# A change to a kernel

A Trainium2 kernel in raw Bass. Each change is traced through the code before it is run; then its result is given, and at the end why.

## The inputs

The reference program's inputs, by name, type and shape:

~~~text
x: float32 [64, 64, 512]
itok_B_0_6: int32 [64]
itok_B_1_198: int32 [64]
cond_1: float32 [64, 1]
itok_B_0_7: int32 [64]
L0_cond_W: float32 [512, 512]
L0_cond_A: float32 [8, 16, 512]
L0_cond_Bm: float32 [8, 512, 16]
L0_cond_scalings: float32 [8]
L1_cond_weights: float32 [200, 64, 64]
L2_cond_Wq: float32 [512, 512]
L2_cond_Wk: float32 [512, 512]
L2_cond_Wv: float32 [512, 512]
L2_cond_Wo: float32 [512, 512]
L3_cond_weights: float32 [8, 64, 64]
~~~

## The kernel

This version passes the check below. Parts that the changes do not touch are left out, as marked.

~~~python
import math
from contextlib import ExitStack
import concourse.bass as bass
from concourse import mybir
F32 = mybir.dt.float32
F32R = mybir.dt.float32r
I32 = mybir.dt.int32
ALU = mybir.AluOpType
ACT = mybir.ActivationFunctionType
AX = mybir.AxisListType
P = 128
SEQS, S, D = 64, 64, 512
NC = D // P
TILES = 2
PT = TILES * P
PAIRS = SEQS * S // PT
PSEQ = PT // S
SEQT = P // S
HEADS, HD = 16, 32
JG = P // HD
HG = 2
# ... lines 22 to 25 left out
NW = 5
W0, WQ, WK, WV, WO = range(NW)
OUT, MIX, SC = (0, 1), (2, 3), (4, 5, 6, 7)
X1T, Q, AT = SC[0:2], (OUT[0], MIX[0]), (OUT[1], MIX[1])
SQ = 32
BLOCKS = PT // SQ
DOWN = OUT[1]
def cond_resid_kernel(nc, x, idx0, idx1, cond, idx3, W, A, Bm, scal, w1, Wq, Wk, Wv, Wo, w3, out):
    x_v = x.rearrange("(i t b) s d -> i (b s) t d", t=TILES, b=SEQT)
    x_blocks = x.rearrange("(i q) (h j) (g n) -> i g j (q h) n", q=PSEQ, j=SQ, g=JG)
# ... lines 36 to 38 left out
    x1_blocks = x1_rows.rearrange("i t (h j) (g n) -> i g j (t h) n", j=SQ, g=JG)
    with ExitStack() as ctx:
        def sb(name, shape, dt=F32):
            return ctx.enter_context(nc.sbuf_tensor(name, shape, dt))
        def sem(name):
            return ctx.enter_context(nc.semaphore(name))
# ... lines 45 to 51 left out
        own_rows = sb("own_rows", [PSEQ * RANK, PSEQ])
        own_half = sb("own_half", [PSEQ * RANK, SEQT])
# ... lines 54 to 57 left out
        idx0_first = sb("idx0_first", [1, PSEQ])
# ... lines 59 to 64 left out
        chosen = sb("chosen", [P, PSEQ])
        beta = sb("beta", [P, SEQS])
        w_hi = sb("w_hi", [P, NW, NC, D], F32R)
        w_lo = sb("w_lo", [P, NW, NC, D], F32R)
# ... lines 69 to 74 stand in the diff
        xT_lo = sb("xT_lo", [P, NC, PT], F32R)
        a_sel = sb("a_sel", [P, NC, PSEQ * RANK])
        b_sel = sb("b_sel", [3 * SEQT * RANK, TILES, D], F32R)
        xa_low = sb("xa_low", [PSEQ * RANK, P])
        xa_sum = sb("xa_sum", [PSEQ * RANK, P])
        xa = sb("xa", [PSEQ * RANK, P])
        xa_hi = sb("xa_hi", [PSEQ * RANK, P], F32R)
# ... lines 82 to 86 left out
        x1T = sb("x1T", [P, NC, PT])
        x1T_hi = sb("x1T_hi", [P, NC, PT], F32R)
        x1T_lo = sb("x1T_lo", [P, NC, PT], F32R)
        qkT = sb("qkT", [P, 2, NC, PT])
# ... lines 91 to 93 left out
        probs = sb("probs", [P, HG, HEADS * S])
        row_max = sb("row_max", [P, HG, HEADS])
        row_sum = sb("row_sum", [P, HG, HEADS])
        row_inv = sb("row_inv", [P, HG, HEADS])
        probsT = sb("probsT", [P, HG, HEADS * S])
        attnT_hi = sb("attnT_hi", [P, NC, PT], F32R)
        attnT_lo = sb("attnT_lo", [P, NC, PT], F32R)
        x2_y = sb("x2_y", [P, 2, TILES, D])
        x2 = x2_y[:, 0]
        y = x2_y[:, 1]
        x_first = x2_y[:, 1]
# ... lines 105 to 111 left out
        xa_first = x2_y[:, 0, 0, 0:PT]
        xa_first_hi = attnT_hi[:, 0, :]
        xa_first_lo = attnT_lo[:, 0, :]
        def as_stage(ap, pattern):
            return ap.rearrange(pattern, d=D)
# ... lines 117 to 124 stand in the diff
        idx0_loaded = sem("idx0_loaded")
        cond_loaded = sem("cond_loaded")
        idx0_cast = sem("idx0_cast")
# ... lines 128 to 135 left out
        xa_first_split = sem("xa_first_split")
# ... lines 137 to 140 left out
        w_loaded = [sem(f"w_loaded{k}") for k in range(NW)]
# ... lines 142 to 149 left out
        consts_step = sem("consts_step")
        diag_added = sem("diag_added")
        turned = sem("turned")
# ... lines 153 to 158 stand in the diff
        x1_first_mm = sem("x1_first_mm")
        x1_mm = sem("x1_mm")
        x1T_mm = sem("x1T_mm")
        k_mm = sem("k_mm")
# ... lines 163 to 175 left out
        xa_summed = sem("xa_summed")
# ... lines 177 to 188 left out
        x1_hi_done = sem("x1_hi_done")
        x1_split = sem("x1_split")
        k_copied_act = sem("k_copied_act")
        k_copied_dve = sem("k_copied_dve")
# ... lines 193 to 200 left out
        probs_done = [sem(f"probs_done{g}") for g in range(HG)]
# ... lines 202 to 206 left out
        x2_added = sem("x2_added")
        y_copied_act = sem("y_copied_act")
        y_copied_dve = sem("y_copied_dve")
# ... lines 210 to 217 stand in the diff
            return bank[ring[g]]
        def heads(ap):
            return ap.rearrange("p (h k) -> p h k", k=S)
        def tok(t):
            return slice(t * P, (t + 1) * P)
        def half(b):
            return slice(b * 64, (b + 1) * 64)
        def key_columns(m, t, r):
            at = (m // 2 * TILES + t) * P + r * S
            return slice(at, at + S)
# ... lines 228 to 236 stand in the diff
        def every_fourth(ap, c):
            return ap.rearrange("q (p c) -> q c p", c=NC)[:, c, :]
        def in_rows_of_b(ap):
# ... lines 240 to 244 left out
        def parted(i):
            return isinstance(i, int)
        def out_banks(i):
            return OUT if after(i, 1) else MIX
# ... lines 249 to 258 stand in the diff
            step(0)
            with engine.Fori(1, LAST_ALIKE + 1) as i:
# ... lines 261 to 264 left out
        def _(sp):
            sp.sem_inc(y_stored, 1)
            def pair_indices(row, rows, i):
                return [sp.value_load(row[0:1, bass.ds(i * PSEQ + n, 1)], min_val=0, max_val=rows - 1)
                        for n in range(PSEQ)]
            def gather(dst, table, at, arrived, moved, which=range(PSEQ)):
                for n in which:
                    t, b = divmod(n, SEQT)
                    sp.dma_start(dst[half(b ^ t if moved else b), t, :],
                                 table[bass.ds(at[n], 1), :, :].rearrange("a c e -> (a c) e")).then_inc(arrived, 16)
            def gather_b(at):
                for n in range(PSEQ):
# ... lines 277 to 281 left out
            def load_x(i):
                for g in range(JG):
                    sp.dma_start(x_in[g * SQ:(g + 1) * SQ], x_blocks[i, g] if isinstance(i, int)
# ... lines 285 to 288 left out
            def store_first_x1():
                sp.wait_ge(x1_first_copied_act, 1)
                sp.wait_ge(x1_first_copied_dve, 1)
                for g in range(JG):
                    rows = slice(g * SQ, (g + 1) * SQ)
                    sp.dma_start(x1_rows[0, :, rows, :].rearrange("t p d -> p t d"), x1_first[rows]).then_inc(x1_stored, 16)
            def store_x1(i):
                sp.wait_ge(x1_copied, SEQT * i)
                for g in range(JG):
                    sp.dma_start(x1_blocks[i, g] if isinstance(i, int)
                                 else x1_blocks[bass.ds(i, 1), g].rearrange("a j b n -> (a j) b n"),
                                 x1_in[g * SQ:(g + 1) * SQ]).then_inc(x1_stored, 16)
            def load_x1_rows(i):
                if after(i, -1):
                    sp.wait_ge(x2_added, TILES * i)
                else:
                    sp.wait_ge(x1_stored, 16 * JG)
# ... lines 306 to 323 left out
            sp.wait_ge(turned_lo, GROUP_B + 1)
# ... lines 325 to 345 left out
            def step(i):
# ... lines 347 to 357 left out
                if after(i, 1):
                    at3 = pair_indices(idx3_row, w3.shape[0], i + 1)
                    sp.wait_ge(w3_ready, i + 1)
                    gather(w3_in, w3, at3, w3_loaded, True, range(PSEQ - 1))
                    sp.wait_ge(x1_stored, 16 * JG * (i + 2))
                    gather(w3_in, w3, at3, w3_loaded, True, range(PSEQ - 1, PSEQ))
# ... lines 364 to 371 left out
        def _(pe):
            def turn(g, pieces, ordered=None):
                earlier = [n for n in range(g) if ring[n] == ring[g]]
                if earlier:
                    pe.wait_ge(turned_lo, earlier[-1] + 1)
                to = in_chunks(bank_of_group(g)) if ordered is None else ordered(bank_of_group(g))
                turn_pieces(g, to, pieces, range(NC))
            def turn_pieces(g, to, pieces, which):
                for c in which:
                    last = nc.tensor.transpose(to[:, c, :], pieces[c], ident[:])
# ... lines 382 to 390 stand in the diff
                        pe.wait_ge(diag_added, 1)
                    else:
                        pe.wait_ge(w_loaded[k], 16)
                turn(GROUPS_OF[k][dc], pieces_of(k, dc))
            def turn_first_x():
                pe.wait_ge(x_first_loaded, 16)
                for t in range(TILES):
                    for c in range(NC):
                        last = nc.tensor.transpose(bank[SC[t]][:, c * P:(c + 1) * P],
                                                   every_fourth(x_first[:, t, :], c), ident[:])
# ... lines 401 to 411 left out
            def first_adapters_down():
                pe.wait_ge(turned_lo, GROUP_A + 1)
                pe.wait_ge(first_copied, TILES)
                for c in range(NC):
                    last = nc.tensor.matmul(bank[XA_FIRST][:, 0:PT], a_all[:, c, :], xT[:, c, :],
                                            start=(c == 0), stop=(c == NC - 1))
                last.then_inc(xa_mm, 1)
            def first_adapters_up():
                pe.wait_ge(turned_lo, GROUP_B + 1)
                pe.wait_ge(xa_first_split, 1)
# ... lines 422 to 438 left out
            def layer0_part(t, c):
                nc.tensor.matmul(bank[MIX[t]][:], xT_hi[:, c, tok(t)], w_hi[:, W0, c, :],
                                 start=(c == 0), stop=False)
                nc.tensor.matmul(bank[MIX[t]][:], xT_hi[:, c, tok(t)], w_lo[:, W0, c, :],
                                 start=False, stop=False)
                nc.tensor.matmul(bank[MIX[t]][:], xT_lo[:, c, tok(t)], w_hi[:, W0, c, :],
# ... lines 445 to 451 left out
            def adapters_up(i, t):
                if t == 0:
                    pe.wait_ge(b_loaded, 16 * 3 * PSEQ * i)
# ... lines 455 to 458 left out
            def mix(rows_of, w_own, out_banks, done):
                for t in range(TILES):
                    for r in range(SEQT):
                        nc.tensor.matmul(bank[out_banks[t]][half(r ^ t), :], w_own[half(r), t, :],
                                         rows_of[half(r), t, :], start=True, stop=True).then_inc(done, 1)
# ... lines 464 to 469 left out
            def layer1():
                for t in range(TILES):
                    for h in range(S // SQ):
                        for r in range(SEQT):
                            for g in range(JG):
                                at = (2 * t + h) * P
                                last = nc.tensor.matmul(
                                    bank[MIX[r]][g * SQ:(g + 1) * SQ, at:at + P], w1_own[half(r), t, h * SQ:(h + 1) * SQ],
                                    x0[half(r), t, g * P:(g + 1) * P], start=True, stop=True)
                last.then_inc(x1_mm, 1)
            def turn_first_x1(t):
                for c in range(NC):
                    last = nc.tensor.transpose(bank[X1T[t]][:, c * P:(c + 1) * P], every_fourth(x1_first[:, t, :], c),
                                               ident[:])
                last.then_inc(x1T_mm, 1)
            def project_T(w, out_banks, m, split=None):
                out_ap = bank[out_banks[m // 2]][:, (m % 2) * PT:(m % 2 + 1) * PT]
                cols = slice(m * P, (m + 1) * P)
                for c in range(NC):
                    nc.tensor.matmul(out_ap, w_hi[:, w, c, cols], x1T_hi[:, c, :], start=(c == 0), stop=False)
                    nc.tensor.matmul(out_ap, w_lo[:, w, c, cols], x1T_hi[:, c, :], start=False, stop=False)
                if split is not None:
                    pe.wait_ge(x1_split, split)
                for c in range(NC):
                    last = nc.tensor.matmul(out_ap, w_hi[:, w, c, cols], x1T_lo[:, c, :], start=False,
                                            stop=(c == NC - 1))
                return last
            def key_part(i, m):
# ... lines 498 to 505 stand in the diff
                if t == 1:
                    if after(i, -1):
                        pe.wait_ge(attn_split, SEQT * i)
                    else:
                        pe.wait_ge(xa_summed, 1)
                for c in range(NC):
                    if x0_of is not None and c == NC - 1:
                        layer1_ready(x0_of)
                    nc.tensor.matmul(bank[OUT[t]][:], x1T_hi[:, c, tok(t)], w_hi[:, WV, c, :],
                                     start=(c == 0), stop=False)
                    nc.tensor.matmul(bank[OUT[t]][:], x1T_hi[:, c, tok(t)], w_lo[:, WV, c, :],
                                     start=False, stop=False)
                    last = nc.tensor.matmul(bank[OUT[t]][:], x1T_lo[:, c, tok(t)], w_hi[:, WV, c, :],
                                            start=False, stop=(c == NC - 1))
                last.then_inc(v_mm, 1)
            def scores(i):
                for mm, k_copied in enumerate((k_copied_act, k_copied_dve)):
                    pe.wait_ge(k_copied, i + 1)
                    pe.wait_ge(q_scaled, 2 * i + mm + 1)
                    for t in range(TILES):
                        for r in range(SEQT):
                            for h in range(2):
                                for j in range(JG):
                                    m, rows = 2 * mm + h, slice(j * HD, (j + 1) * HD)
                                    last = nc.tensor.matmul(bank[SC[j]][half(h), key_columns(m, t, r)],
# ... lines 531 to 533 left out
            def turn_probs(i, g, pieces):
                for at in pieces:
                    n, c = divmod(at, NC)
                    last = nc.tensor.transpose(bank[SC[2 * g + n]][:, c * P:(c + 1) * P],
                                               probs[:, g, at * P:(at + 1) * P], ident[:])
                    if at % NC == NC - 1:
                        last.then_inc(pT_mm, 1)
            def pT_copied(i, groups):
                pe.wait_ge(pT_copied_act, HG * i + groups)
# ... lines 543 to 566 stand in the diff
                if after(i, 1):
                    pe.wait_ge(v_copied, TILES * (i + 1) + t + 1)
                    if t == 0:
# ... lines 570 to 573 left out
                if t == 1 and after(i, 3):
                    pe.wait_ge(xa_summed, i + 3)
                at = bank[out_banks(i)[t]]
                for c in range(NC):
                    nc.tensor.matmul(at[:], attnT_hi[:, c, tok(t)], w_hi[:, WO, c, :], start=(c == 0), stop=False)
                    nc.tensor.matmul(at[:], attnT_hi[:, c, tok(t)], w_lo[:, WO, c, :], start=False, stop=False)
# ... lines 580 to 583 left out
                for c in range(NC):
                    last = nc.tensor.matmul(at[:], attnT_lo[:, c, tok(t)], w_hi[:, WO, c, :],
                                            start=False, stop=(c == NC - 1))
                last.then_inc(x2_mm, 1)
            def layer3_ready(i):
                pe.wait_ge(w3_ready, i + 1)
                pe.wait_ge(x2_added, TILES * (i + 1))
            def layer3(i):
# ... lines 592 to 597 stand in the diff
                if not nxt:
                    last_step(i)
                    return
                layer0(i + 1)
                if not prev:
# ... lines 603 to 607 left out
                if prev and not nxt2:
# ... lines 609 to 612 left out
                if prev:
# ... lines 614 to 619 left out
                if nxt2:
                    pe.wait_ge(probs_done[1], i + 1)
                    turn_probs(i, 1, range(8))
# ... lines 623 to 661 stand in the diff
                    layer2_out(i - 1, t)
                pe.wait_ge(probs_done[0], i + 1)
                turn_probs(i, 0, range(8))
                pe.wait_ge(probs_done[1], i + 1)
                turn_probs(i, 1, range(8))
                layer3_ready(i - 1)
                layer3(i - 1)
                pT_copied(i, HG)
# ... lines 670 to 674 left out
            for c in range(NC):
                if c == NC - 1:
                    pe.wait_ge(first_copied, TILES)
                turn_part(W0, c)
            pe.wait_ge(a_loaded, 16)
            turn(GROUP_A, [every_fourth(a_nat, c) for c in range(NC)])
            pe.wait_ge(b_ordered, 1)
            turn(GROUP_B, [b_nat[:, c, :] for c in range(NC)], in_rows_of_b)
            for c in range(NC):
                pe.wait_ge(turned_lo, GROUPS_OF[W0][c] + 1)
# ... lines 685 to 688 left out
                else:
                    turn_part(WK, c - 1)
            first_adapters_up()
            turn_part(WK, 3)
            pe.wait_ge(w_loaded[WQ], 16)
            first_q = GROUPS_OF[WQ][0]
            turn_pieces(first_q, in_chunks(bank_of_group(first_q)), pieces_of(WQ, 0), range(NC - 1))
            layer1_ready(0)
            turn_pieces(first_q, in_chunks(bank_of_group(first_q)), pieces_of(WQ, 0), range(NC - 1, NC))
            first_layer1()
            for c in (1, 2):
                turn_part(WQ, c)
            pe.wait_ge(x1_first_copied_act, 1)
            pe.wait_ge(turned_lo, GROUPS_OF[WK][-1] + 1)
            turn_first_x1(0)
# ... lines 704 to 723 stand in the diff
            for t in range(TILES):
                layer2_out(PAIRS - 1, t)
            pe.wait_ge(w3_ready, PAIRS)
            pe.wait_ge(x2_added, TILES * (PAIRS - 1) + 1)
            for r in range(SEQT):
                nc.tensor.matmul(bank[MIX[0]][half(r), :], w3_own[half(r), 0, :], x2[half(r), 0, :],
# ... lines 730 to 732 left out
            for n, to in enumerate((MIX[1], OUT[0])):
                for r in range(SEQT):
                    nc.tensor.matmul(bank[to][half(1 - r), 0:HALF_D], w3_own[half(r), 1, :],
                                     x2[half(r), 1, n * HALF_D:(n + 1) * HALF_D], start=True, stop=True)\
                        .then_inc(y_mm, 1)
        @block.scalar
        def _(act):
            def copy(dst, src):
# ... lines 741 to 746 stand in the diff
                          Bm.rearrange("n (p c) r -> p n (c r)", c=NC)).then_inc(b_in_loaded, 16)
            def take_hi(g, dst, src=None):
                act.wait_ge(turned, g + 1)
                copy(dst, bank_of_group(g) if src is None else src).then_inc(turned_hi, 1)
            def x_hi(i):
# ... lines 752 to 754 left out
                copy(xT_hi[:], xT[:]).then_inc(xT_hi_done, 1)
            def select_a(i):
                if not (isinstance(i, int) and i == 0):
                    act.wait_ge(xa_mm, i)
                for n in range(PSEQ):
                    at = act.value_load(idx0_row[0:1, bass.ds(i * PSEQ + n, 1)], min_val=0, max_val=ADAPTERS - 1)
                    last = copy(a_sel[:, :, n * RANK:(n + 1) * RANK], a_all[:, :, bass.ds(at * RANK, RANK)])
                last.then_inc(a_ready, 1)
            def xa_low_part(i):
                act.wait_ge(xa_mm, i + 1)
                copy(xa_low[:], bank[DOWN][half(1), 0:P]).then_inc(xa_low_done, 1)
            def xa_hi_part(i):
                act.wait_ge(xa_scaled, i)
                copy(xa_hi[:], xa[:]).then_inc(xa_hi_done, 1)
                act.wait_ge(xa_hi_done, i)
                if not (isinstance(i, int) and i == 0):
                    act.wait_ge(x0_mm, TILES * i)
                n = SEQT * RANK
                for t in range(TILES):
                    for part in (0, 2):
                        last = copy(xa_parts[part * n:(part + 1) * n, t, :], xa_hi[t * n:(t + 1) * n, :])
                last.then_inc(xa_hi_placed, 1)
            def x0_copy(i):
                act.wait_ge(x0_mm, TILES * i + 1)
                copy(x0[:, 0, :], bank[MIX[0]]).then_inc(x0_copied_act, 1)
            def first_x1_copy():
                act.wait_ge(x1_first_mm, SEQT)
                copy(x1_first[:, 0, :], bank[MIX[0]]).then_inc(x1_first_copied_act, 1)
            def first_x1T_hi():
                for t in range(TILES):
                    act.wait_ge(x1T_mm, t + 1)
                    copy(x1T_hi[:, :, tok(t)], in_chunks(bank[X1T[t]])).then_inc(x1_hi_done, 1)
            def x1_copy(i):
                act.wait_ge(x1_stored, 16 * JG * i)
                act.wait_ge(x1_turned, PSEQ * i)
                for r in range(SEQT):
                    copy(own_blocks(r), bank[MIX[r]].rearrange("p (t n) -> p t n", t=TILES))\
                        .then_inc(x1_copied, 1)
            def x1T_hi_part(i):
                act.wait_ge(v_mm, TILES * i)
                for t in range(TILES):
                    act.wait_ge(x1_turned, PSEQ * (i - 1) + SEQT * (t + 1))
                    copy(x1T_hi[:, :, tok(t)], x1T[:, :, tok(t)]).then_inc(x1_hi_done, 1)
            def copy_k(i):
                act.wait_ge(k_mm, 2 * i + 1)
                copy(kT[:, 0:2, :], bank[MIX[0]].rearrange("p (m n) -> p m n", n=PT)).then_inc(k_copied_act, 1)
            def copy_v(i, t):
                act.wait_ge(v_mm, TILES * i + t + 1)
                copy(v[:, t, :], bank[OUT[t]]).then_inc(v_copied, 1)
            def exp(i, g):
                act.wait_ge(s_less_max, HG * i + g + 1)
                nc.scalar.activation(probs[:, g, :], probs[:, g, :], ACT.Exp).then_inc(exp_done, 1)
            def copy_pT(i, g):
                act.wait_ge(pT_mm, 2 * (HG * i + g) + 2)
                copy(probsT[:, g, BANK:2 * BANK], bank[SC[2 * g + 1]]).then_inc(pT_copied_act, 1)
            def copy_y(i):
                act.wait_ge(y_stored, 1 + 16 * i)
                act.wait_ge(y_mm, TILES * SEQT * i + SEQT)
                copy(y[:, 0, :], bank[y_banks(i)[0]]).then_inc(y_copied_act, 1)
            def step(i):
                prev, nxt, nxt2 = after(i, -1), after(i, 1), after(i, 2)
# ... lines 816 to 819 left out
                if prev:
# ... lines 821 to 827 left out
                if prev:
# ... lines 829 to 832 left out
                    if nxt2:
                        xa_hi_part(i + 2)
# ... lines 835 to 837 left out
                else:
                    copy_v(i, 1)
                    copy_pT(i, 0)
                    x1T_hi_part(i + 1)
# ... lines 842 to 852 stand in the diff
                    copy_k(i + 1)
                    copy_y(i - 1)
                act.wait_ge(av_mm, i + 1)
                for r in range(SEQT):
                    copy(attn_of(attnT_hi[:], r), attn_bank(r)).then_inc(attn_hi_done, 1)
            def last_step(i):
                for g in range(HG):
                    copy_pT(i, g)
                copy_y(i - 1)
# ... lines 862 to 867 stand in the diff
            for t in range(TILES):
                act.wait_ge(xT_mm, t + 1)
                copy(xT_hi[:, :, tok(t)], in_chunks(bank[SC[t]])).then_inc(first_hi_done, 1)
            load_w(WK, Wk)
            for t in range(TILES):
                act.wait_ge(first_lo_done, t + 1)
# ... lines 874 to 879 stand in the diff
            nc.scalar.activation(b_hi[:], bank_of_group(GROUP_B), ACT.Copy,
# ... lines 881 to 889 stand in the diff
            first_x1_copy()
            for c in (1, 2):
# ... lines 892 to 907 stand in the diff
            act.wait_ge(y_stored, 1 + 16 * (PAIRS - 1))
            act.wait_ge(y_mm, TILES * SEQT * (PAIRS - 1) + SEQT)
            copy(y[:, 0, :], bank[MIX[0]]).then_inc(y_copied_act, 1)
            act.wait_ge(y_mm, TILES * SEQT * (PAIRS - 1) + 3 * SEQT)
            copy(y[:, 1, HALF_D:D], bank[OUT[0]][:, 0:HALF_D]).then_inc(y_copied_act, 1)
        @block.vector
        def _(dve):
            def copy(dst, src):
                return nc.vector.tensor_copy(dst, src)
            def rest(dst, whole, hi):
                return nc.vector.tensor_tensor(dst, whole, hi.bitcast(F32), ALU.subtract)
            def take_lo(g, dst, hi, src=None):
                dve.wait_ge(turned_hi, g + 1)
                rest(dst, bank_of_group(g) if src is None else src, hi).then_inc(turned_lo, 1)
            def turn_x(i):
                dve.wait_ge(x_loaded, 16 * JG * i)
# ... lines 924 to 926 left out
                nc.vector.transpose(xT[:].rearrange("p c (b j) -> p b c j", j=SQ),
                                    x_in[:].rearrange("p b (e c) -> p b c e", c=NC)).then_inc(x_turned, 1)
            def x_lo(i):
                dve.wait_ge(xT_hi_done, i)
                rest(xT_lo[:], xT[:], xT_hi[:]).then_inc(xT_split, 1)
            def sum_xa(i):
                dve.wait_ge(xa_low_done, i)
                nc.vector.tensor_tensor(xa_sum[:], bank[DOWN][half(0), 0:P], xa_low[:], ALU.add)\
                    .then_inc(xa_summed, 1)
            def scale_xa(i):
                dve.wait_ge(xa_summed, i)
                nc.vector.tensor_tensor(
                    xa[:].rearrange("p (b s) -> p b s", s=S), xa_sum[:].rearrange("p (b s) -> p b s", s=S),
                    own_half[:].unsqueeze(2).to_broadcast([PSEQ * RANK, SEQT, S]), ALU.mult).then_inc(xa_scaled, 1)
            def xa_lo_part(i):
# ... lines 942 to 945 left out
                for t in range(TILES):
                    rows = slice(t * n, (t + 1) * n)
                    last = rest(xa_parts[n:2 * n, t, :], xa[rows, :], xa_hi[rows, :])
                last.then_inc(xa_lo_placed, 1)
            def x0_copy(i):
                dve.wait_ge(x0_mm, TILES * (i + 1))
                copy(x0[:, 1, :], bank[MIX[1]]).then_inc(x0_copied_dve, 1)
            def first_x1_copy():
                dve.wait_ge(x1_first_mm, TILES * SEQT)
                copy(x1_first[:, 1, :], bank[MIX[1]]).then_inc(x1_first_copied_dve, 1)
            def first_x1T_lo():
                for t in range(TILES):
                    dve.wait_ge(x1_hi_done, t + 1)
                    rest(x1T_lo[:, :, tok(t)], in_chunks(bank[X1T[t]]), x1T_hi[:, :, tok(t)]).then_inc(x1_split, 1)
            def turn_x1(i):
# ... lines 961 to 963 left out
                for t in range(TILES):
                    for r in range(SEQT):
                        nc.vector.transpose(
                            x1T[:, :, own_tokens(t, r ^ t)].rearrange("p c (b j) -> p b c j", j=SQ),
                            bank[MIX[r]][:, t * PT:(t + 1) * PT].rearrange("p (b e c) -> p b c e", b=S // SQ, c=NC))\
                            .then_inc(x1_turned, 1)
            def x1T_lo_part(i):
                dve.wait_ge(x1_hi_done, TILES * (i + 1))
                rest(x1T_lo[:], x1T[:], x1T_hi[:]).then_inc(x1_split, TILES)
            def copy_k(i):
                dve.wait_ge(k_mm, 2 * (i + 1))
                copy(kT[:, 2:4, :], bank[MIX[1]].rearrange("p (m n) -> p m n", n=PT)).then_inc(k_copied_dve, 1)
            def scale_q(i, halves=range(2)):
                for n in halves:
                    dve.wait_ge(q_mm, 2 * i + n + 1)
                    nc.vector.tensor_tensor(
                        qT[:, 2 * n:2 * n + 2, :].rearrange("p m (q s) -> p m q s", s=S),
                        bank[Q[n]].rearrange("p (m q s) -> p m q s", m=2, s=S),
                        beta[:, bass.ds(i * PSEQ, PSEQ)].unsqueeze(1).unsqueeze(3)
                        .to_broadcast([P, 2, PSEQ, S]), ALU.mult).then_inc(q_scaled, 1)
            def mask_and_max(i, g):
                dve.wait_ge(s_mm, i + 1)
                for n in range(2):
                    last = nc.vector.tensor_tensor(
                        heads(probs[:, g, n * BANK:(n + 1) * BANK]), heads(bank[SC[2 * g + n]]),
                        mask[:].unsqueeze(1).to_broadcast([P, HEADS // 2, S]), ALU.add)
                last.then_inc(s_masked, 1)
                dve.wait_ge(s_masked, HG * i + g + 1)
                nc.vector.tensor_reduce(row_max[:, g, :], heads(probs[:, g, :]), AX.X, ALU.max).then_inc(s_max, 1)
            def sums(i, g):
                dve.wait_ge(exp_done, HG * i + g + 1)
                nc.vector.tensor_reduce(row_sum[:, g, :], heads(probs[:, g, :]), AX.X, ALU.add).then_inc(sum_done, 1)
                dve.wait_ge(sum_done, HG * i + g + 1)
                nc.vector.reciprocal(row_inv[:, g, :], row_sum[:, g, :]).then_inc(inv_done, 1)
                if g == 1:
                    dve.wait_ge(inv_done, HG * i + g + 1)
# ... lines 1000 to 1002 left out
            def copy_y(i):
                dve.wait_ge(y_stored, 1 + 16 * i)
                dve.wait_ge(y_mm, TILES * SEQT * (i + 1))
                copy(y[:, 1, :], bank[y_banks(i)[1]]).then_inc(y_copied_dve, 1)
# ... lines 1007 to 1010 left out
            def copy_pT(i, g):
                dve.wait_ge(pT_mm, 2 * (HG * i + g) + 1)
                copy(probsT[:, g, 0:BANK], bank[SC[2 * g]]).then_inc(pT_copied_dve, 1)
            def step(i):
                prev, nxt, nxt2 = after(i, -1), after(i, 1), after(i, 2)
                for g in range(HG):
                    mask_and_max(i, g)
                if not prev:
                    turn_x(2)
                sums(i, 0)
                if not prev:
# ... lines 1022 to 1026 left out
                if prev:
# ... lines 1028 to 1037 left out
                else:
                    turn_x1(i + 1)
                    for g in range(HG):
                        copy_pT(i, g)
# ... lines 1042 to 1051 stand in the diff
                if after(i, 3):
                    turn_x(i + 3)
                if prev:
                    copy_k(i + 1)
                scale_q(i + 1, range(1))
                if not parted(i):
                    scale_q(i + 1, range(1, 2))
                if prev:
                    copy_y(i - 1)
                for r in range(SEQT):
                    dve.wait_ge(attn_hi_done, SEQT * i + r + 1)
                    rest(attn_of(attnT_lo[:], r), attn_bank(r), attn_of(attnT_hi[:], r)).then_inc(attn_split, 1)
                if parted(i):
                    scale_q(i + 1, range(1, 2))
            def last_step(i):
                for t in range(TILES):
                    add_x1(i - 1, t)
                for g in range(HG):
                    copy_pT(i, g)
                copy_y(i - 1)
                for t in range(TILES):
                    dve.wait_ge(av_mm, i + t + 1)
                    copy(last_attn(attnT_hi[:], t, 1), last_attn_bank(t, 1)).then_inc(last_hi_done, 1)
                    dve.wait_ge(attn_hi_done, SEQT * i + t + 1)
                    rest(last_attn(attnT_lo[:], t, 0), last_attn_bank(t, 0), last_attn(attnT_hi[:], t, 0))\
                        .then_inc(attn_split, 1)
# ... lines 1078 to 1083 stand in the diff
            dve.wait_ge(idx0_loaded, 16)
            copy(idx0_first[:], idx0_row[:, 0:PSEQ]).then_inc(idx0_cast, 1)
            for t in range(TILES):
                dve.wait_ge(first_hi_done, t + 1)
                rest(xT_lo[:, :, tok(t)], in_chunks(bank[SC[t]]), xT_hi[:, :, tok(t)]).then_inc(first_lo_done, 1)
            dve.wait_ge(ident_step, 2)
            dve.wait_ge(w_loaded[W0], 16)
# ... lines 1091 to 1102 left out
            nc.vector.tensor_tensor(chosen[:], bank[ROWS][:, SEQS + ADAPTERS:SEQS + ADAPTERS + PSEQ],
                                    adapter_of[:].to_broadcast([P, PSEQ]), ALU.is_equal).then_inc(chosen_ready, 1)
            take_matrix(W0)
            dve.wait_ge(turned_hi, GROUP_A + 1)
            copy(a_all[:, 2:4, :], in_chunks(bank_of_group(GROUP_A))[:, 2:4, :]).then_inc(turned_lo, 1)
            dve.wait_ge(turned_hi, GROUP_B + 1)
            nc.vector.scalar_tensor_tensor(b_lo[:], bank_of_group(GROUP_B), scal_rows[:, 0:1], b_hi[:].bitcast(F32),
                                           ALU.mult, ALU.subtract).then_inc(turned_lo, 1)
            dve.wait_ge(xa_mm, 1)
            dve.wait_ge(chosen_ready, 1)
            nc.vector.tensor_tensor(
                xa_first.rearrange("p (q s) -> p q s", s=S), bank[XA_FIRST][:, 0:PT].rearrange("p (q s) -> p q s", s=S),
                chosen[:].unsqueeze(2).to_broadcast([P, PSEQ, S]), ALU.mult).then_inc(xa_first_masked, 1)
            dve.wait_ge(xa_first_hi_done, 1)
# ... lines 1117 to 1122 stand in the diff
            first_x1_copy()
            for c in (1, 2):
                take_lo(GROUPS_OF[WQ][c], w_lo[:, WQ, c, :], w_hi[:, WQ, c, :])
            first_x1T_lo()
            take_lo(GROUPS_OF[WQ][3], w_lo[:, WQ, 3, :], w_hi[:, WQ, 3, :])
            def by_tile(ap, t, r):
                return ap.rearrange("p (i t r) -> p i t r", t=TILES, r=SEQT)[:, :, t, r]
            for t in range(TILES):
                for r in range(SEQT):
# ... lines 1132 to 1145 stand in the diff
            in_steps(dve, step)
            for t in range(TILES):
# ... lines 1148 to 1150 left out
            copy(y[:, 1, 0:HALF_D], bank[MIX[1]][:, 0:HALF_D]).then_inc(y_copied_dve, 1)
        @block.gpsimd
        def _(pool):
# ... lines 1154 to 1156 left out
            def build_w1(i):
# ... lines 1158 to 1161 left out
                pool.wait_ge(w1_loaded, 16 * (1 + PSEQ) + 16 * PSEQ * i)
                add_identity(w1_own, w1_in).then_inc(w1_ready, 1)
            def build_w3(i):
                if not (isinstance(i, int) and i == 0):
                    pool.wait_ge(y_mm, TILES * SEQT * i)
                pool.wait_ge(w3_loaded, 16 * (1 + PSEQ) + 16 * PSEQ * i)
# ... lines 1168 to 1171 left out
            def step(i):
                for g in range(HG):
                    pool.wait_ge(s_max, HG * i + g + 1)
                    with_rows(ALU.subtract, g, row_max, s_less_max)
                pool.wait_ge(inv_done, HG * i + 1)
# ... lines 1177 to 1191 left out
            nc.gpsimd.affine_select(out=own_rows[:], in_=own_rows[:], compare_op=ALU.is_ge, fill=0.0, base=0,
                                    pattern=[[-RANK, PSEQ]], channel_multiplier=1).then_inc(consts_step, 1)
# ... lines 1194 to 1199 left out
            nc.gpsimd.affine_select(out=own_rows[:], in_=own_rows[:], compare_op=ALU.is_ge, fill=0.0, base=RANK - 1,
                                    pattern=[[RANK, PSEQ]], channel_multiplier=-1).then_inc(consts_step, 1)
            pool.wait_ge(ident_step, 2)
            pool.wait_ge(consts_step, 8)
            for b in range(SEQT):
                nc.gpsimd.tensor_copy(mask[half(b), :], block_mask[half(b), half(b)]).then_inc(consts_step, 1)
                pool.wait_ge(consts_step, 9 + 2 * b)
                nc.gpsimd.tensor_copy(own[half(b), :], ident[half(b), half(b)]).then_inc(consts_step, 1)
                pool.wait_ge(consts_step, 10 + 2 * b)
            nc.gpsimd.tensor_tensor(own_half[:], own_rows[:, 0:SEQT], own_rows[:, SEQT:PSEQ], ALU.add)\
# ... lines 1210 to 1238 left out
~~~

## The check

Each version is built for the chip and then run in the instruction-level simulator with its race detector on. The run must end, and the outputs must be finite and agree with the reference within bounds. A version can fail by a data race, a semaphore race, a deadlock, NaN or inf, wrong values, a read of memory that it has not written, or a refusal by the build. The simulator fills memory that was never written with NaN and refuses most reads of bytes that still belong to an earlier tile. The race detector takes semaphore waits and drains, with what follows from them, as order. Queue order serves between TensorE's matmuls and transposes, except in the row-tile case below; on another engine it does not order a compute instruction's write after an earlier compute instruction's read, whatever the distance. It also counts as data races, when nothing orders them, two engines on one PSUM bank and 32-partition quadrant, reads included; two matmuls from different row tiles of one tiling mode into one bank and quadrant; and two Pool instructions in which different Q7 cores both read or both write the same 16 partitions, the cores being counted from each operand's start partition. A wait on an engine's compute instruction covers its earlier compute instructions. Most reads of SBUF or PSUM bytes last written under another tensor's name are refused, padding included.

## Change 1, to the kernel above

~~~diff
--- before.py
+++ after.py
@@ -69,6 +69,7 @@
         a_all = sb("a_all", [P, NC, P])
         b_hi = sb("b_hi", [P, D], F32R)
         b_lo = sb("b_lo", [P, D], F32R)
+        w_whole = sb("w_whole", [P, NC, NC, P])
         x_in = sb("x_in", [P, BLOCKS, P])
         xT = sb("xT", [P, NC, PT])
         xT_hi = sb("xT_hi", [P, NC, PT], F32R)
@@ -117,8 +118,8 @@
         stage = {W0: as_stage(probsT[:], "p t (c d) -> p (t c) d"),
                  WK: as_stage(probs[:], "p t (c d) -> p (t c) d"),
                  WQ: qkT[:].rearrange("p a c n -> p (a c n)").rearrange("p (c d) -> p c d", d=D),
-                 WV: as_stage(probsT[:], "p t (c d) -> p (t c) d"),
-                 WO: x2_y[:].rearrange("p a t d -> p (a t) d")}
+                 WV: probsT[:].rearrange("p t n -> p (t n)").rearrange("p (b n) -> p b n", n=P),
+                 WO: x2_y[:].rearrange("p a t d -> p (a t d)").rearrange("p (b n) -> p b n", n=P)}
         diagonal = bass.AP(tensor=probsT, offset=0, ap=[[HG * HEADS * S, P], [D + P, NC], [1, P]])
         banks = ctx.enter_context(nc.psum_tensor("banks", [P, 8 * BANK], F32))
         bank = [banks[:, b * BANK:(b + 1) * BANK] for b in range(8)]
@@ -153,6 +154,9 @@
         turned_hi = sem("turned_hi")
         turned_lo = sem("turned_lo")
         tables_done = sem("tables_done")
+        part_turned = sem("part_turned")
+        part_hi_done = sem("part_hi_done")
+        part_split = sem("part_split")
         xT_mm = sem("xT_mm")
         xa_mm = sem("xa_mm")
         x0_mm = sem("x0_mm")
@@ -210,8 +214,8 @@
         w1_ready = sem("w1_ready")
         w3_ready = sem("w3_ready")
         GROUP_A, GROUP_B = 4, 5
-        GROUPS_OF = {W0: range(0, 4), WK: range(6, 10), WQ: range(10, 14), WV: range(14, 18), WO: range(18, 22)}
-        ring = [0, 6, 7, 4, 5, 6, 7, 4, 5, 6, 0, 7, 6, 7, 6, 7, 6, 7, 0, 5, 6, 7]
+        GROUPS_OF = {W0: range(0, 4), WK: range(6, 10), WQ: range(10, 14)}
+        ring = [0, 6, 7, 4, 5, 6, 7, 4, 5, 6, 0, 7, 6, 7]
         XA_FIRST, ROWS = 0, 1
         GROUPS = len(ring)
         def bank_of_group(g):
@@ -228,9 +232,9 @@
         def own_tokens(t, r):
             return slice(t * P + r * S, t * P + (r + 1) * S)
         def attn_of(ap, r):
-            return ap.rearrange("p m (t b s) -> p b m t s", t=TILES, b=SEQT)[:, r]
+            return ap.rearrange("p j (t b s) -> p b j t s", t=TILES, b=SEQT)[:, r]
         def attn_bank(r):
-            return bank[AT[r]].rearrange("p (m t s) -> p m t s", m=NC, t=TILES)
+            return bank[AT[r]].rearrange("p (j t s) -> p j t s", j=NC, t=TILES)
         def own_blocks(r):
             by_half = x1_in[:].rearrange("p (b h) n -> p b (h n)", h=S // SQ)
             return by_half[:, 0:4:3, :] if r == 0 else by_half[:, 1:3, :]
@@ -249,10 +253,16 @@
         def y_banks(i):
             return SC[0:2] if after(i, 2) else OUT
         def last_attn(ap, t, r):
-            return ap.rearrange("p m (t b s) -> p m t b s", t=TILES, b=SEQT)[:, :, t, r]
+            return ap.rearrange("p j (t b s) -> p j t b s", t=TILES, b=SEQT)[:, :, t, r]
         def last_attn_bank(t, r):
-            return bank[SC[TILES * t + r]][:, 0:PT].rearrange("p (m s) -> p m s", m=NC)
+            return bank[SC[TILES * t + r]][:, 0:PT].rearrange("p (j s) -> p j s", j=NC)
         HALF_D = D // 2
+        PARTS_V, PARTS_O = range(NC), range(NC, 2 * NC)
+        def matrix_part(w, n):
+            k = WV if n in PARTS_V else WO
+            return w[:, k, :, n % NC * P:(n % NC + 1) * P]
+        def whole_part(n):
+            return w_whole[:, n % NC]
         block = ctx.enter_context(nc.Block())
         LAST_ALIKE = PAIRS - 4
         def in_steps(engine, step):
@@ -382,9 +392,7 @@
                 if which[-1] == NC - 1:
                     last.then_inc(turned, 1)
             def pieces_of(k, dc):
-                if k != WO:
-                    return [every_fourth(stage[k][:, oc, :], dc) for oc in range(NC)]
-                return [stage[k][:, oc, dc * P:(dc + 1) * P] for oc in range(NC)]
+                return [every_fourth(stage[k][:, oc, :], dc) for oc in range(NC)]
             def turn_part(k, dc):
                 if dc == 0:
                     if k == W0:
@@ -498,8 +506,8 @@
                 last = project_T(WK, MIX, m, split=TILES * (i + 1) if m == 0 else None)
                 if m % 2 == 1:
                     last.then_inc(k_mm, 1)
-            def query_part(m):
-                last = project_T(WQ, Q, m)
+            def query_part(m, split=None):
+                last = project_T(WQ, Q, m, split)
                 if m % 2 == 1:
                     last.then_inc(q_mm, 1)
             def values(i, t, x0_of=None):
@@ -543,24 +551,24 @@
                 pe.wait_ge(pT_copied_dve, HG * i + groups)
             def attend():
                 for t in range(TILES):
-                    for m in range(NC):
+                    for j in range(JG):
                         for r in range(SEQT):
-                            for j in range(JG):
+                            for m in range(NC):
                                 at = j % 2 * BANK + (m // 2 * TILES + t) * P + m % 2 * S
                                 head = (JG * m + j) * HD
                                 last = nc.tensor.matmul(
-                                    attn_bank(r)[j * HD:(j + 1) * HD, m, t, :], v[half(r), t, head:head + HD],
+                                    attn_bank(r)[m * HD:(m + 1) * HD, j, t, :], v[half(r), t, head:head + HD],
                                     probsT[half(r), j // 2, at:at + S], start=True, stop=True)
                 last.then_inc(av_mm, 1)
             def attend_last():
                 for t in range(TILES):
-                    for m in range(NC):
+                    for j in range(JG):
                         for r in range(SEQT):
-                            for j in range(JG):
+                            for m in range(NC):
                                 at = j % 2 * BANK + (m // 2 * TILES + t) * P + m % 2 * S
                                 head = (JG * m + j) * HD
                                 last = nc.tensor.matmul(
-                                    last_attn_bank(t, r)[j * HD:(j + 1) * HD, m, :], v[half(r), t, head:head + HD],
+                                    last_attn_bank(t, r)[m * HD:(m + 1) * HD, j, :], v[half(r), t, head:head + HD],
                                     probsT[half(r), j // 2, at:at + S], start=True, stop=True)
                     last.then_inc(av_mm, 1)
             def layer2_out(i, t):
@@ -592,6 +600,8 @@
                 mix(x2, w3_own, y_banks(i), y_mm)
             def step(i):
                 prev, nxt, nxt2 = after(i, -1), after(i, 1), after(i, 2)
+                if not prev:
+                    pe.wait_ge(part_split, len(PARTS_V))
                 values(i, 0)
                 if prev:
                     values(i, 1)
@@ -623,39 +633,35 @@
                 if not prev:
                     pe.wait_ge(v_copied, TILES)
                     adapters_down(2)
-                    turn_part(WO, 0)
+                pe.wait_ge(x1_hi_done, TILES * (i + 2))
+                if not prev:
+                    for m in range(2):
+                        query_part(m, split=TILES * (i + 2) if m == 0 else None)
                 pe.wait_ge(x1_copied, SEQT * i + 1)
-                pe.wait_ge(x1_hi_done, TILES * (i + 2))
                 for m in range(NC):
                     if m == 2:
                         pe.wait_ge(x1_copied, SEQT * (i + 1))
                     key_part(i + 1, m)
-                    if not prev and m > 0:
-                        if m == 1:
-                            pT_copied(0, HG)
-                        turn_part(WO, m)
                 if not prev:
-                    pe.wait_ge(turned_lo, GROUPS_OF[WO][0] + 1)
-                for m in range(NC):
+                    pT_copied(i, HG)
+                    pe.wait_ge(xa_summed, 2)
+                    attend()
+                for m in range(NC) if prev else range(2, NC):
                     if m == 2:
                         pe.wait_ge(k_copied_act, i + 2)
-                    if m == (1 if parted(i) else 3):
+                    if prev and m == (1 if parted(i) else 3):
                         pe.wait_ge(k_copied_dve, i + 2)
                         pT_copied(i, HG)
-                        if prev:
-                            layer3_ready(i - 1)
-                        else:
-                            pe.wait_ge(xa_summed, 2)
+                        layer3_ready(i - 1)
                     query_part(m)
-                    if m == (1 if parted(i) else 3):
-                        if prev:
-                            layer3(i - 1)
+                    if prev and m == (1 if parted(i) else 3):
+                        layer3(i - 1)
                         attend()
                 if prev:
                     pe.wait_ge(y_copied_act, i)
                     pe.wait_ge(y_copied_dve, i)
                 else:
-                    pe.wait_ge(turned_lo, GROUPS_OF[WO][-1] + 1)
+                    pe.wait_ge(part_split, len(PARTS_V) + len(PARTS_O))
                 scores(i + 1)
             def last_step(i):
                 for t in range(TILES):
@@ -704,20 +710,15 @@
             pe.wait_ge(x1_first_copied_dve, 1)
             turn_first_x1(1)
             turn_part(WQ, 3)
-            turn_part(WV, 0)
             pe.wait_ge(x1_hi_done, TILES)
             for m in range(NC):
                 key_part(0, m)
-                if m == 0:
-                    pe.wait_ge(tables_done, PSEQ)
-                else:
-                    turn_part(WV, m)
+            pe.wait_ge(tables_done, PSEQ)
             pe.wait_ge(turned_lo, GROUPS_OF[WQ][-1] + 1)
             for m in range(NC):
                 if m == 2:
                     pe.wait_ge(k_copied_act, 1)
                 query_part(m)
-            pe.wait_ge(turned_lo, GROUPS_OF[WV][-1] + 1)
             adapters_down(1)
             scores(0)
             in_steps(pe, step)
@@ -741,6 +742,10 @@
                 return nc.scalar.activation(dst, src, ACT.Copy)
             def load_w(k, matrix):
                 act.dma_start(stage[k], matrix.rearrange("(c p) d -> p c d", p=P)).then_inc(w_loaded[k], 16)
+            def load_blocks(k, matrix):
+                for g in range(JG):
+                    act.dma_start(stage[k][g * SQ:(g + 1) * SQ],
+                                  matrix.rearrange("(b j) (g n) -> g j b n", j=SQ, g=JG)[g]).then_inc(w_loaded[k], 16)
             act.dma_start(x_first, x_v[0]).then_inc(x_first_loaded, 16)
             load_w(W0, W)
             act.dma_start(b_in.rearrange("p (n e) -> p n e", n=ADAPTERS),
@@ -842,11 +847,10 @@
                     x1_copy(i + 1)
                     copy_pT(i, 1)
                     xa_low_part(2)
-                    take_hi(GROUPS_OF[WO][0], w_hi[:, WO, 0, :])
+                    xa_hi_part(2)
+                    for n in PARTS_O[1:]:
+                        part_hi(n)
                     copy_k(1)
-                    for c in range(1, NC):
-                        take_hi(GROUPS_OF[WO][c], w_hi[:, WO, c, :])
-                    xa_hi_part(2)
                 if nxt2:
                     x_hi(i + 2)
                 if prev:
@@ -862,6 +866,9 @@
                 for t in range(TILES):
                     act.wait_ge(av_mm, i + t + 1)
                     copy(last_attn(attnT_hi[:], t, 0), last_attn_bank(t, 0)).then_inc(attn_hi_done, 1)
+            def part_hi(n):
+                act.wait_ge(part_turned, n + 1)
+                copy(matrix_part(w_hi, n), whole_part(n)).then_inc(part_hi_done, 1)
             def take_matrix(k):
                 for c, g in enumerate(GROUPS_OF[k]):
                     take_hi(g, w_hi[:, k, c, :])
@@ -874,6 +881,7 @@
                 copy(xT[:, :, tok(t)], in_chunks(bank[SC[t]])).then_inc(first_copied, 1)
             load_w(WQ, Wq)
             take_matrix(W0)
+            load_blocks(WV, Wv)
             take_hi(GROUP_A, a_all[:, 0:2, :], in_chunks(bank_of_group(GROUP_A))[:, 0:2, :])
             act.wait_ge(turned, GROUP_B + 1)
             act.wait_ge(scal_step, 2)
@@ -881,9 +889,11 @@
                                  scale=scal_rows[:, 0:1]).then_inc(turned_hi, 1)
             act.wait_ge(xa_first_masked, 1)
             copy(xa_first_hi, xa_first).then_inc(xa_first_hi_done, 1)
-            load_w(WV, Wv)
             for c in range(3):
                 take_hi(GROUPS_OF[WK][c], w_hi[:, WK, c, :])
+                part_hi(c)
+            act.wait_ge(xa_first_split, 1)
+            load_blocks(WO, Wo)
             x0_copy(0)
             take_hi(GROUPS_OF[WK][3], w_hi[:, WK, 3, :])
             take_hi(GROUPS_OF[WQ][0], w_hi[:, WQ, 0, :])
@@ -892,16 +902,13 @@
                 take_hi(GROUPS_OF[WQ][c], w_hi[:, WQ, c, :])
             first_x1T_hi()
             take_hi(GROUPS_OF[WQ][3], w_hi[:, WQ, 3, :])
-            load_w(WO, Wo)
-            take_hi(GROUPS_OF[WV][0], w_hi[:, WV, 0, :])
+            part_hi(3)
             x_hi(1)
-            take_hi(GROUPS_OF[WV][1], w_hi[:, WV, 1, :])
             copy_k(0)
-            for c in (2, 3):
-                take_hi(GROUPS_OF[WV][c], w_hi[:, WV, c, :])
             act.wait_ge(turned_lo, GROUP_A + 1)
             act.wait_ge(idx0_loaded, 16)
             select_a(1)
+            part_hi(PARTS_O[0])
             xa_low_part(1)
             xa_hi_part(1)
             in_steps(act, step)
@@ -1042,10 +1049,11 @@
                     x1T_lo_part(i + 1)
                     sum_xa(2)
                     scale_xa(2)
-                    for c in range(NC):
-                        if c == NC - 1:
-                            copy_k(1)
-                        take_lo(GROUPS_OF[WO][c], w_lo[:, WO, c, :], w_hi[:, WO, c, :])
+                    for n in PARTS_O[2:]:
+                        turn_w(n)
+                    for n in PARTS_O[1:]:
+                        part_lo(n)
+                    copy_k(1)
                 if nxt2:
                     xa_lo_part(i + 2)
                     x_lo(i + 2)
@@ -1078,6 +1086,20 @@
                     dve.wait_ge(last_hi_done, t + 1)
                     rest(last_attn(attnT_lo[:], t, 1), last_attn_bank(t, 1), last_attn(attnT_hi[:], t, 1))\
                         .then_inc(attn_split, 1)
+            def turn_w(n):
+                k, first = (WV, PARTS_V[0]) if n in PARTS_V else (WO, PARTS_O[0])
+                if n == first:
+                    dve.wait_ge(w_loaded[k], 16 * JG)
+                if k == WO:
+                    dve.wait_ge(part_split, n - NC + 1)
+                blocks = stage[k][:, NC * (n - first):NC * (n - first + 1), :]
+                nc.vector.transpose(
+                    whole_part(n).rearrange("p c (b j) -> p b c j", j=SQ),
+                    blocks.rearrange("p b (e c) -> p b c e" if k == WV else "p b (c e) -> p b c e", c=NC))\
+                    .then_inc(part_turned, 1)
+            def part_lo(n):
+                dve.wait_ge(part_hi_done, n + 1)
+                rest(matrix_part(w_lo, n), whole_part(n), matrix_part(w_hi, n)).then_inc(part_split, 1)
             def take_matrix(k):
                 for c, g in enumerate(GROUPS_OF[k]):
                     take_lo(g, w_lo[:, k, c, :], w_hi[:, k, c, :])
@@ -1117,6 +1139,7 @@
             rest(xa_first_lo, xa_first, xa_first_hi).then_inc(xa_first_split, 1)
             for c in range(3):
                 take_lo(GROUPS_OF[WK][c], w_lo[:, WK, c, :], w_hi[:, WK, c, :])
+                turn_w(c)
             x0_copy(0)
             take_lo(GROUPS_OF[WK][3], w_lo[:, WK, 3, :], w_hi[:, WK, 3, :])
             take_lo(GROUPS_OF[WQ][0], w_lo[:, WQ, 0, :], w_hi[:, WQ, 0, :])
@@ -1132,14 +1155,16 @@
                     nc.vector.tensor_scalar(by_tile(beta[:], t, r), by_tile(bank[ROWS][:, 0:SEQS], t, r ^ t), BETA_MAX,
                                             1.0 / math.sqrt(HD), ALU.min, ALU.mult).then_inc(tables_done, 1)
             dve.wait_ge(tables_done, PSEQ)
-            take_lo(GROUPS_OF[WV][0], w_lo[:, WV, 0, :], w_hi[:, WV, 0, :])
+            turn_w(3)
             turn_x(1)
-            for c in (1, 2):
-                take_lo(GROUPS_OF[WV][c], w_lo[:, WV, c, :], w_hi[:, WV, c, :])
+            for n in PARTS_V:
+                part_lo(n)
             copy_k(0)
-            take_lo(GROUPS_OF[WV][3], w_lo[:, WV, 3, :], w_hi[:, WV, 3, :])
             x_lo(1)
+            turn_w(PARTS_O[0])
             scale_q(0)
+            turn_w(PARTS_O[1])
+            part_lo(PARTS_O[0])
             sum_xa(1)
             scale_xa(1)
             xa_lo_part(1)
~~~

### Trace

1. The hunks, in the diff's order.
 - `w_whole` [P,4,4,128] fp32 is added: 8 KiB per partition.
 - `stage[WV]` and `stage[WO]` become [P,16,128] views of `probsT` and `x2_y`.
 - Semaphores `part_turned`, `part_hi_done` and `part_split` are added.
 - `GROUPS_OF` and `ring` lose the WV and WO groups (14 to 21).
 - `attn_of`, `attn_bank`, `last_attn` and `last_attn_bank` are renamed from m to j; helpers `matrix_part` and `whole_part` are added.
 - `pieces_of` loses its WO case; `query_part` gains `split`.
 - `attend` and `attend_last` swap partition and column roles: `[m * HD:(m + 1) * HD, j, ...]`.
 - PE `step` gains a `part_split` wait and a new order for pair 0: query 0 and 1, keys, attend, query 2 and 3. The PE prologue loses its WV turns.
 - ACT gains `load_blocks` and `part_hi`, with earlier loads. DVE gains `turn_w` and `part_lo`.

2. Does the new WV layout match x1T? `load_blocks` puts M[32b+j, 128g+n] at stage[32g+j, b, n]. `turn_w` for WV splits n as (e c), so w[32g+e, c, 32b+j] = M[32b+j, 128g+4e+c]. x1T holds feature 4p+c at partition p, chunk c, by `every_fourth`. With p=32g+e this is 128g+4e+c. It matches.

3. Does WO match attnT? `turn_w` for WO splits n as (c e), giving w[32g+e, c, o] = M[o, 128g+32c+e]. `attend` puts head 4m+j, element d, at partition 32m+d, column block j. That is feature 32(4m+j)+d = 128m+32j+d, so g=m, c=j, e=d. `attend_last` uses the same split with `"p (j s)"`. The values agree. Row half r still goes to bank AT[r], so the two row tiles keep different banks.

4. Is `w_whole` reused safely? Part 4 rewrites slot 0 after `dve.wait_ge(part_split, n - NC + 1)`, which is 1. `part_lo(0)` made that increment after `part_hi_done` >= 1, so both reads of the slot are finished. Parts 5, 6 and 7 wait for 2, 3 and 4. ACT's `part_hi(n)` waits `part_turned >= n + 1`, and each semaphore has one incrementing engine in rising order. Closed.

5. Are the stages free when the loads land? The WV load follows `take_matrix(W0)` on ACT, which waits `turned` up to 4, so the PE reads of `probsT` have ended. Later `copy_pT(0, g)` writes `probsT`. It waits `pT_mm`, which PE reaches after `pe.wait_ge(part_split, len(PARTS_V))`, and that covers `turn_w(3)`. The WO load follows `act.wait_ge(xa_first_split, 1)`, closing the `xa_first` reads in `x2_y`; the `x_first` reads closed with `xT_mm`. `turn_w` waits 16 * JG = 64 for four DMAs, the full count. The aliases in lines 105 to 111 are not printed.

6. Is there a cycle at the start? DVE runs `turn_w(3)`, `turn_x(1)`, `part_lo(0..3)`, `copy_k(0)`, `x_lo(1)`, `turn_w(4)`, `scale_q(0)`. ACT runs `part_hi(3)`, `x_hi(1)`, `copy_k(0)`, `select_a(1)`, `part_hi(4)`. Each wait is met by an earlier item on the other queue. In step 0 ACT runs `xa_low_part(2)`, `xa_hi_part(2)`, `part_hi(5..7)`, `copy_k(1)`. DVE runs `sum_xa(2)`, `scale_xa(2)`, `turn_w(6)`, `turn_w(7)`, `part_lo(5..7)`, `copy_k(1)`. No cycle appears in the printed lines.

7. Which banks does the removed ring wait leave open? Before `scores(0)`, `turned_lo` >= 14 covers groups 12 and 13 in banks 6 and 7. The `x1_split` wait in `key_part(0, 0)` covers X1T in banks 4 and 5. `tables_done` covers ROWS in bank 1. Closed.

8. Step 0 on PE, early queries. `query_part(0)` and `query_part(1)` write Q[0] = bank 0. Its last reader, `copy_v(0, 0)`, is covered by `pe.wait_ge(v_copied, TILES)`. The x1T_lo operand is covered by the split wait, `x1_split` >= 4. Safe.

9. Step 0 on PE, keys then attend. `key_part(1, m)` writes `MIX`: m=0,1 to bank 2 and m=2,3 to bank 3, after which `k_mm` is 4. The new lines follow at once: `pT_copied(i, HG)`, `pe.wait_ge(xa_summed, 2)`, `attend()`. `AT` is `(OUT[1], MIX[1])`, banks 1 and 3, so `attend` writes bank 3 for r=1 over all four quadrants. The reader of the keys in bank 3 is DVE `copy_k(1)`: `copy(kT[:, 2:4, :], bank[MIX[1]]...)`, signalled by `k_copied_dve`. Does anything make PE wait for that copy?

10. In the old code `pe.wait_ge(k_copied_dve, i + 2)` stood before `attend()` for every step. It now stands under `if prev and m == ...`, and step 0 has `prev` false. `pT_copied` counts `copy_pT(0, g)`, which DVE runs before `turn_w(6)`. `xa_summed` = 2 comes from `sum_xa(2)`, also before `copy_k(1)`; between them stand `scale_xa(2)`, two turns and three `part_lo`. `attend` itself has no wait. The next `k_copied_dve` wait is inside `scores(1)`, too late. `k_copied_act` covers bank 2 only and is also later.

11. So PE writes bank 3 while DVE's read of it is unordered, on every schedule. In practice DVE, held behind `part_lo(5..7)`, would often copy attention data as keys. The Trainium skill's PSUM page says that a TensorE write and a VectorE read in one bank and quadrant at once raise a collision, with no arbitration; a semaphore must separate them.

12. Space: `w_whole` adds 8 KiB and the total cannot be formed from the printed lines. Bank 1 in `attend` is covered by `xa_summed` >= 2, which follows `xa_low_done` 2. PE's `part_split` >= 8 before `scores(1)` covers WO for `layer2_out(0, t)`.

13. Weighing: layouts, slot reuse and the stage loads close. The open access found is `attend()` in step 0 on bank 3 against DVE `copy_k(1)`, with no wait anywhere to order it. Wrong key values would follow from it, but the unordered pair should be reported first. The forecast is a data race on that PSUM bank.

Verdict before the run: it fails with a data race (chance of passing: 4 in 100).

### Result

The version failed with a data race.

~~~text
PsumBankConflict: PSUM bank conflict (core 0): DVE READ(banks) and the earlier PE WRITE(banks) both use PSUM bank 3, partitions 0-31, and nothing orders them: the earlier instruction is PE instruction #472 and engine DVE is only synchronized with PE instructions through #459.
Prior Instruction I-1741 :  PE Matmult out=[dt.float32@banks_set+1664:[[4096, 32], [1, 64]]] in=[dt.float32@probsT_set+131584:[[2048, 64], [1, 64]], dt.float32@v_set+65568:[[1024, 64], [1, 32]]] start_tensor_calc=True stop_tensor_calc=True tile_size=(64, 32) tile_position=(64, 0) 
Current Instruction I-4035 : DVE TensorCopy wait:S[k_mm]>=4 out=[dt.float32@qkT_set+1536:[[2048, 128], [1, 512]]] in=[dt.float32@banks_set+1536:[[4096, 128], [1, 512]]]  update:S[k_copied_dve]++1
~~~

## Trying a fix

Steps 9 to 11 found it: PE #472 is the thirteenth `attend()` matmul after #459 (r=1, j=1, m=0), and DVE's `copy_k(1)`, waiting `k_mm` >= 4, reads bank 3 unordered. The repair must put `k_copied_dve` >= 2 before step 0's `attend()`.

~~~diff
--- before.py
+++ after.py
@@ -645,4 +645,5 @@
                 if not prev:
                     pT_copied(i, HG)
+                    pe.wait_ge(k_copied_dve, i + 2)
                     pe.wait_ge(xa_summed, 2)
                     attend()
~~~

At step 0 the count is 2, from `copy_k(0)` and `copy_k(1)`, so `attend()` follows the read of bank 3. No cycle appears: `copy_k(1)` needs `k_mm` 4, already issued, and `part_lo(5..7)`, fed by ACT's `part_hi(5..7)`, which waits for nothing from `attend()`. No space is added. The remaining risk is a later fault hidden in left-out lines, such as the aliases or loads into `x2_y`. Chance of passing: 88 in 100.

The patched version passed the check.

The run confirms that the patched version passes the check; it was not run on a chip. The patch cures the fault by ordering `copy_k(1)` before `attend()`. It also holds back the first four matmuls of `attend()`, those of r=0 that write bank 1, which need no order after that copy. The cause's "must put `k_copied_dve` >= 2 before step 0's `attend()`" is too strong: ahead of its first r=1 matmul would do.

## Why change 1 failed

The deciding rule is in the check and in the Trainium skill's PSUM page: two engines on one bank and quadrant need a semaphore between them. Before the change, `pe.wait_ge(k_copied_dve, i + 2)` stood outside `prev`, so it preceded `attend()` in step 0 too. On a chip, accesses that meet in time would raise `PSUM_COLLISION`, and the read could return wrong data. Even without overlap in time, a late copy would take attention data as keys (not run).

The trace in hindsight. Steps 9 and 10 decided the case, and both hold: `attend()` overwrites the keys' bank, and no wait on PE reaches the DVE copy first.

Step 5 left the unprinted aliases open, and step 12 left the space total open. The patched version keeps the new stages, loads and `w_whole`, so for the check both are settled, as are the layouts of steps 2 and 3 and the slot reuse of step 4. Step 6 says that each wait is met by an earlier item on the other queue. That is false as worded: `copy_k(0)` and `scale_q(0)` wait for PE, and `turn_w(4)` waits for `part_split` from DVE's own queue. Its conclusion stands, for the patched version ran without a deadlock. The wrong keys in step 11 were not observed. The trace named no second fault, and the run of the patched version showed none.

To carry over. When a reordering moves a bank's overwrite or puts a wait under a condition, list every other engine's access to that PSUM bank and quadrant for each branch. Check that a wait still orders each earlier one before the overwrite: a wait on that access, on a later compute instruction or an explicit drain of its engine, or on something that follows from any of these.
